# Dense work cut into quarter units, and a rearranged output projection, weight-tile reuse and output stores for the last attention block

A Trainium2 kernel in raw Bass for eight cores, reviewed for correctness before it was run.

## The reference

~~~python
import numpy as np
import jax
import jax.numpy as jnp
def _softmax(x, axis=-1):
    return jax.nn.softmax(x, axis=axis)
def _gelu(x):
    return jax.nn.gelu(x, approximate=True)
def _silu(x):
    return jax.nn.silu(x)
def _sigmoid(x):
    return jax.nn.sigmoid(x)
def _layernorm(x, axis=-1, eps=1e-5):
    m = jnp.mean(x, axis=axis, keepdims=True)
    v = jnp.var(x, axis=axis, keepdims=True)
    return (x - m) / jnp.sqrt(v + eps)
def _scatter_add(tgt, idx, src, axis=0):
    return tgt.at[idx].add(src)
def _segment_sum(src, seg, n):
    return jax.ops.segment_sum(src, seg, n)
kernel_name = 'mk_prb_d1_jaxref_2048_974eb0'
def setup_inputs(seed: int = 0):
    np.random.seed(seed)
    _w = jnp.asarray
    def _L0_attn_setup():
        import jax, jax.numpy as jnp
        import numpy as np
        NUM_HEADS = 16
        WINDOW = 128
        PERSIST = 16
        key = jax.random.key(seed)
        ks = jax.random.split(key, 6)
        B, S, D, L = (2, 2048, 2048, 512)
        sd = 1.0 / np.sqrt(D)
        sl = 1.0 / np.sqrt(L)
        return {'x': jax.random.normal(ks[0], (B, S, D), dtype=jnp.float32), 'Wq': jax.random.normal(ks[1], (D, D), dtype=jnp.float32) * sd, 'Wkv': jax.random.normal(ks[2], (D, L), dtype=jnp.float32) * sd, 'Wk': jax.random.normal(ks[3], (L, D), dtype=jnp.float32) * sl, 'Wv': jax.random.normal(ks[4], (L, D), dtype=jnp.float32) * sl, 'Wo': jax.random.normal(ks[5], (D, D), dtype=jnp.float32) * sd}
    _L0_attn_in = _L0_attn_setup()
    def _L0_ffn_setup():
        import jax, jax.numpy as jnp
        import numpy as np
        B, S, D, DFF = (4, 4096, 2048, 8192)
        CAPACITY_FACTOR = 0.5
        K = int(CAPACITY_FACTOR * S)
        key = jax.random.key(seed)
        ks = jax.random.split(key, 5)
        hidden_states = jax.random.normal(ks[0], (B, S, D), dtype=jnp.float32)
        router_weight = jax.random.normal(ks[1], (D,), dtype=jnp.float32) * 0.02
        router_bias = jnp.zeros((1,), dtype=jnp.float32)
        w1 = jax.random.normal(ks[2], (D, DFF), dtype=jnp.float32) * (1.0 / np.sqrt(D))
        b1 = jnp.zeros((DFF,), dtype=jnp.float32)
        w2 = jax.random.normal(ks[3], (DFF, D), dtype=jnp.float32) * (1.0 / np.sqrt(DFF))
        b2 = jnp.zeros((D,), dtype=jnp.float32)
        return {'hidden_states': hidden_states, 'router_weight': router_weight, 'router_bias': router_bias, 'w1': w1, 'b1': b1, 'w2': w2, 'b2': b2}
    _L0_ffn_in = _L0_ffn_setup()
    _d = {
        "L0_attn_x": _L0_attn_in["x"],
        "L0_attn_Wq": _L0_attn_in["Wq"],
        "L0_attn_Wkv": _L0_attn_in["Wkv"],
        "L0_attn_Wk": _L0_attn_in["Wk"],
        "L0_attn_Wv": _L0_attn_in["Wv"],
        "L0_attn_Wo": _L0_attn_in["Wo"],
        "L0_ffn_router_weight": _L0_ffn_in["router_weight"],
        "L0_ffn_router_bias": _L0_ffn_in["router_bias"],
        "L0_ffn_w1": _L0_ffn_in["w1"],
        "L0_ffn_b1": _L0_ffn_in["b1"],
        "L0_ffn_w2": _L0_ffn_in["w2"],
        "L0_ffn_b2": _L0_ffn_in["b2"],
    }
    _x0 = _d["L0_attn_x"]
    _d["L0_attn_x"] = jax.random.normal(jax.random.fold_in(jax.random.key(seed), 1), (16, 2048, 2048), dtype=_x0.dtype)
    del _x0
    return _d
def reference(L0_attn_x, L0_attn_Wq, L0_attn_Wkv, L0_attn_Wk, L0_attn_Wv, L0_attn_Wo, L0_ffn_router_weight, L0_ffn_router_bias, L0_ffn_w1, L0_ffn_b1, L0_ffn_w2, L0_ffn_b2):
    def _L0_attn_ref(x, Wq, Wkv, Wk, Wv, Wo):
        import jax, jax.numpy as jnp
        import numpy as np
        NUM_HEADS = 16
        WINDOW = 128
        PERSIST = 16
        B, S, D = x.shape
        H = NUM_HEADS
        hd = D // H
        scale = hd ** (-0.5)
        q = (x @ Wq).reshape(B, S, H, hd)
        kv_latent = x @ Wkv
        k = (kv_latent @ Wk).reshape(B, S, H, hd)
        v = (kv_latent @ Wv).reshape(B, S, H, hd)
        qi = jnp.arange(S)[:, None]
        ki = jnp.arange(S)[None, :]
        mask = (ki <= qi) & ((qi - ki < WINDOW) | (ki < PERSIST))
        scores = jnp.einsum('bqhd,bkhd->bhqk', q, k) * scale
        scores = jnp.where(mask[None, None], scores, jnp.finfo(scores.dtype).min)
        attn = jax.nn.softmax(scores, axis=-1)
        out = jnp.einsum('bhqk,bkhd->bqhd', attn, v).reshape(B, S, D)
        return out @ Wo
    def _L0_ffn_ref(hidden_states, router_weight, router_bias, w1, b1, w2, b2):
        import jax, jax.numpy as jnp
        import numpy as np
        B, S, D, DFF = (4, 4096, 2048, 8192)
        CAPACITY_FACTOR = 0.5
        K = int(CAPACITY_FACTOR * S)
        b, s, d = hidden_states.shape
        scores = jnp.einsum('bsd,d->bs', hidden_states, router_weight) + router_bias[0]
        top_scores, indices = jax.lax.top_k(scores, K)
        weights = jax.nn.sigmoid(top_scores)
        selected = jnp.take_along_axis(hidden_states, indices[:, :, None], axis=1)
        h = jax.nn.gelu(jnp.einsum('bkd,df->bkf', selected, w1) + b1)
        processed = jnp.einsum('bkf,fd->bkd', h, w2) + b2
        weighted = processed * weights[:, :, None]
        flat = hidden_states.reshape(b * s, d)
        flat_idx = (indices + jnp.arange(b)[:, None] * s).reshape(-1)
        out = flat.at[flat_idx].add(weighted.reshape(b * K, d))
        return out.reshape(b, s, d)
    x = L0_attn_x
    xn = _layernorm(x, axis=-1)
    x = x + _L0_attn_ref(xn, L0_attn_Wq, L0_attn_Wkv, L0_attn_Wk, L0_attn_Wv, L0_attn_Wo) + _L0_ffn_ref(xn, L0_ffn_router_weight, L0_ffn_router_bias, L0_ffn_w1, L0_ffn_b1, L0_ffn_w2, L0_ffn_b2)
    return x
~~~

## The kernel before

This version passed the check below.

Parts that the change does not touch are left out, as marked.

~~~python
import numpy as np
import ml_dtypes
import concourse.bass as bass
import concourse.mybir as mybir
from concourse.bass_utils import run_bass_kernel_spmd
F32 = mybir.dt.float32
BF16 = mybir.dt.bfloat16
AF = mybir.ActivationFunctionType
ALU = mybir.AluOpType
AX = mybir.AxisListType
BF = ml_dtypes.bfloat16
NCORES = 8
BPC = 2
S = 2048
Dm = 2048
DFF = 8192
L = 512
H = 16
HD = 128
PER = 16
BLK = 512
NB = BPC * S // BLK
BPB = S // BLK
NS = BLK // 128
NIT = NS * H
N_IT = NB * NIT
FB = 1024
NFB = BPC * S // FB
FS = FB // 128
SCALE = float(1.0 / np.sqrt(HD))
NEGBIG = -1.0e30
EPS = 1e-5
RT = 10
KS = 6
RB = 6
KC = 128 + PER
KW = KC + 128
GH = 4
T_WKV, T_WQ, T_WK, T_WV, T_WO, T_W1, T_W2 = 0, 4, 20, 24, 28, 44, 108
N_TILES = 172
N_FT = N_TILES - T_W1
def _build_masks():
    m = np.full((3, 128, KW), NEGBIG, dtype=np.float32)
    r = np.arange(128)[:, None]
    j = np.arange(128)[None, :]
    m[:, :, KC:][:, j <= r] = 0.0
    m[1, :, :128][(j < PER) | (j > r)] = 0.0
    m[2, :, :128][j > r] = 0.0
    m[2, :, 128:KC] = 0.0
    return m.astype(BF)
class Plan:
    def __init__(self):
        self.units = []
        self.index = {}
        self.ring = []
        self.ring_end = []
        self.first_tile = {}
        self.parts = {}
        self.nslots = {}
        self.evac = []
        self.n_evac = {"V": 0, "A": 0}
        for key in [("rw",), ("b1",), ("rb",)] + [("b2", j) for j in range(4)]:
            self.unit(key, "A")
        for u in range(4):
            self.transposes(0, u)
        for fb in range(NFB):
            self.ffn(fb)
        self.ffn_units = len(self.units)
        for p in range(-1, NB + 1):
            self.period(p)
        self.slots = [(p, l) for p in range(-1, NB + 1) for l in range(self.nslots[p])]
        self.base = [(m, sl, pr) for m in range(NB - 1) for sl in range(4) for pr in range(2)]
        self.base += [(NB - 1, sl, pr) for pr in range(2) for sl in range(4)]
    def tiles(self, ids):
        n = len(self.ring)
        self.ring += ids
        self.ring_end += [None] * len(ids)
        return n
    def unit(self, key, engine, n=None):
        g = len(self.units)
        self.units.append(key)
        self.index[key] = g
        self.first_tile[g] = n
        self.n_evac[engine] += 1
        self.evac.append((engine, self.n_evac[engine]))
        return g
    def transposes(self, fb, u):
        self.unit(("tr", fb, u, 0), "V")
        self.unit(("tr", fb, u, 1), "A" if fb == 0 else "V")
    def ffn(self, fb):
        for q in range(4):
            for g in range(4):
                n = self.tiles([T_W1 + (q * 4 + g) * 4 + r for r in range(4)])
                first = q == 0 and g == 0
                order = [(jj, half) for jj in range(4) for half in range(2)]
                if first:
                    order = [(jj, half) for half in range(2) for jj in range(4)]
                for jj, half in order:
                    if fb == 0 and first and (jj, half) == (0, 1):
                        for u in range(4, FS):
                            self.transposes(0, u)
                    self.unit(("f1", fb, q, g * 4 + jj, half), "A", n)
                self.ring_end[n:n + 4] = [len(self.units)] * 4
                if q == 0 and g == 1:
                    self.unit(("gate", fb, 0), "A")
                    self.unit(("gate", fb, 1), "A")
            for sl in range(4):
                n = self.tiles([T_W2 + (q * 4 + sl) * 4 + r for r in range(4)])
                for s in range(FS):
                    self.unit(("f2", fb, q, sl, s), "V", n)
                    i = sl * FS + s
                    if q == 3 and fb + 1 < NFB and i % 3 == 2 and i // 3 < FS:
                        self.transposes(fb + 1, i // 3)
                self.ring_end[n:n + 4] = [len(self.units)] * 4
    def period(self, p):
        todo = []
        def whole(key, engine, n):
            todo.append((self.unit(key, engine, n), 0, 1))
        def halves(key, engine, n):
            g = self.unit(key, engine, n)
            todo.append((g, 0, 2))
            todo.append((g, 1, 2))
        def out(m, subs):
            for sl in range(4):
                n = self.tiles([T_WO + sl * 4 + r for r in range(4)])
                for s in subs:
                    halves(("wo", m, sl, s), "V", n)
                self.ring_end[n:n + 4] = [len(self.units)] * 4
        if 1 <= p < NB:
            out(p - 1, range(NS))
        if p + 1 < NB:
            n = self.tiles([T_WKV + r for r in range(4)])
            for j in range(4):
                halves(("kvl", p + 1, j), "A", n)
            self.ring_end[n:n + 4] = [len(self.units)] * 4
            for g in range(4):
                n = self.tiles([T_WQ + g * 4 + r for r in range(4)])
                for j in range(4):
                    halves(("q", p + 1, g * 4 + j), "V", n)
                self.ring_end[n:n + 4] = [len(self.units)] * 4
            for t in range(4):
                n = self.tiles([T_WK + t])
                for j in range(4):
                    whole(("k", p + 1, t * 4 + j), "A", n)
                self.ring_end[n] = len(self.units)
            for t in range(4):
                n = self.tiles([T_WV + t])
                for s in range(NS):
                    whole(("v", p + 1, t, s), "V", n)
                self.ring_end[n] = len(self.units)
        if p == NB - 1:
            out(p, (0, 1))
        if p == NB:
            out(p - 1, (2, 3))
        cost = {"wo": 8, "kvl": 8, "q": 8, "k": 4, "v": 4}
        if 0 <= p < NB:
            total = sum(cost[self.units[g][0]] for g, _, _ in todo)
            self.nslots[p] = NIT
            done = 0
            for part in todo:
                key = self.units[part[0]]
                c = cost[key[0]]
                first = 2 * H + 5 if key[:2] == ("wo", p) else 0
                l = max(first, min(NIT - 1, int((done + c / 2) * NIT / total)))
                self.parts.setdefault((p, l), []).append(part)
                done += c
        else:
            first = 0 if p < 0 else 4
            l = first - 1
            for part in todo:
                if part[1] == 0:
                    l += 1
                self.parts.setdefault((p, l), []).append(part)
            self.nslots[p] = l + 2
    def finished(self, slot):
        return [g for g, part, of in self.parts.get(slot, []) if part == of - 1]
    def evacuated(self, key):
        return self.evac[self.index[key]]
def build():
    nc = bass.Bass("TRN2", target_bir_lowering=False)
    P = Plan()
    U = P.index
    x_d = nc.dram_tensor("x", [BPC, S, Dm], F32, kind="ExternalInput").ap()
    wq_d = nc.dram_tensor("wq", [Dm, Dm], F32, kind="ExternalInput").ap()
    wkv_d = nc.dram_tensor("wkv", [Dm, L], F32, kind="ExternalInput").ap()
    wk_d = nc.dram_tensor("wk", [L, Dm], F32, kind="ExternalInput").ap()
    wv_d = nc.dram_tensor("wv", [L, Dm], F32, kind="ExternalInput").ap()
    wo_d = nc.dram_tensor("wo", [Dm, Dm], F32, kind="ExternalInput").ap()
    rw_d = nc.dram_tensor("rw", [Dm], F32, kind="ExternalInput").ap()
    rb_d = nc.dram_tensor("rb", [1], F32, kind="ExternalInput").ap()
    w1_d = nc.dram_tensor("w1", [Dm, DFF], F32, kind="ExternalInput").ap()
    b1_d = nc.dram_tensor("b1", [DFF], F32, kind="ExternalInput").ap()
    w2_d = nc.dram_tensor("w2", [DFF, Dm], F32, kind="ExternalInput").ap()
    b2_d = nc.dram_tensor("b2", [Dm], F32, kind="ExternalInput").ap()
    y_d = nc.dram_tensor("y", [BPC, S, Dm], F32, kind="ExternalOutput").ap()
    wt_d = nc.dram_tensor("wt", [N_TILES, 128, 4, 512], BF16).ap()
    xnT_d = nc.dram_tensor("xnT_d", [NB, 128, 16, BLK], BF16).ap()
    acc_d = nc.dram_tensor("acc_d", [NFB, 4, 128, FS, 512], F32).ap()
# ... lines 199 to 201 left out
    def tile_source(t):
# ... lines 203 to 206 left out
        elif t < T_WV:
            w, r, c = wk_d, 0, t - T_WK
        elif t < T_WO:
            w, r, c = wv_d, 0, t - T_WV
        elif t < T_W1:
            w, r, c = wo_d, (t - T_WO) % 4, (t - T_WO) // 4
        elif t < T_W2:
            w, r, c = w1_d, (t - T_W1) % 4, (t - T_W1) // 4
        else:
            q, rest = (t - T_W2) // 16, (t - T_W2) % 16
            w, r, c = w2_d, q * 4 + rest % 4, rest // 4
        return w[r * 512:(r + 1) * 512,
                 c * 512:(c + 1) * 512].rearrange("(c p) n -> p c n", p=128)
    _BASE = 16512
# ... lines 221 to 232 left out
    b2bc = A("b2bc", [128, 4, 512], BF16, o + 3072)
    s0c = A("s0c", [128, NB * NS], F32, o + 7168)
    s1c = A("s1c", [128, NB * NS], F32, o + 7296)
    rstd = A("rstd", [128, NB * NS], F32, o + 7424)
    vareps = A("vareps", [128, NB * NS], F32, o + 7552)
    mhalf = A("mhalf", [128, 1], F32, o + 7680)
    tgate = A("tgate", [128, NB * NS], F32, o + 7712)
    gcol = A("gcol", [128, NB * NS], F32, o + 7840)
    bnst = [A("bnst%d" % j, [128, 24], F32, o + 7968 + 96 * j) for j in range(2)]
    mvar = [A("mvar%d" % j, [128, 2], F32, o + 8160 + 32 * j) for j in range(2)]
# ... lines 243 to 253 left out
    hT = A("hT", [128, 16, FB], BF16, o_hT)
    xnT2 = A("xnT2", [128, 2, 16, BLK], BF16, o_xnT)
    xln = [A("xln%d" % j, [128, Dm], F32, o_ln + 8192 * j) for j in range(2)]
    xn = [A("xn%d" % j, [128, 16, 128], BF16, o_ln + 16384 + 4096 * j) for j in range(2)]
    xn0 = [A("xn0_%d" % j, [128, 16, 128], BF16, o_ln + 4096 * j) for j in range(6)]
    b2stage = A("b2stage", [1, Dm], BF16, o_hT + 28672)
    qT = [A("qT0", [128, H, BLK], BF16, o_ln), A("qT1", [128, H, BLK], BF16, o_acc)]
    vper = [A("vper%d" % j, [128, Dm], BF16, o_ln + 16384 + 4096 * j) for j in range(2)]
    vbuf = A("vbuf", [128, KS, Dm], BF16, o_acc + 16384)
    base = [A("base%d" % j, [128, 2, 512], F32, o_acc + 40960 + 4096 * j)
            for j in range(RB)]
    kbuf = A("kbuf", [128, H, KS, KC], BF16, o_hT)
    kvlatT = A("kvlatT", [128, 4, BLK], BF16, o_hT + 27648)
    kper = [A("kper%d" % j, [128, H, PER], BF16, o_hT + 31744 + 512 * j) for j in range(2)]
    xnT = [A("xnT%d" % j, [128, 16, BLK], BF16, o_xnT + 16384 * j) for j in range(2)]
    ps_f = [nc.alloc_psum_tensor("ps%d" % j, [128, 512], F32) for j in range(8)]
    ps_d, ps_s, ps_p, ps_o = ps_f[0:4], ps_f[4:6], ps_f[6], ps_f[7]
# ... lines 271 to 276 left out
    def sem(name):
        return nc.alloc_semaphore(name)
# ... lines 279 to 291 left out
    v_gate, v_ini, v_b2 = sem("v_gate"), sem("v_ini"), sem("v_b2")
    l_base = [sem("l_base%d" % j) for j in range(RB)]
    st_y = [sem("st_y%d" % j) for j in range(RB)]
    l_xnT = [sem("l_xnT%d" % j) for j in range(2)]
    g_k, v_per = sem("g_k"), sem("v_per")
# ... lines 297 to 301 left out
    def wait_evicted(e, key):
        engine, n = P.evacuated(key)
        e.wait_ge(evac_sem[engine], n)
    def wait_ffn_evicted(e, j):
        g = max(g for g in range(P.ffn_units - 8, P.ffn_units) if g % 8 == j)
        engine, n = P.evac[g]
        e.wait_ge(evac_sem[engine], n)
    def wait_tile(e, n):
        j = n % RT
        if n < N_FT:
            e.wait_ge(lc_ring[j], 16 * (n // RT + 1))
        else:
            e.wait_ge(l_ring[j], 16 * (n // RT + 1 - len(range(j, N_FT, RT))))
    def wait_stored(e, n):
        e.wait_ge(st_ring[n % RT], 16 * (n // RT + 1))
    def wait_x0(e, u):
        e.wait_ge(l_x0[u], 32 if u < 4 else 16)
    def x_rows(fb, u):
        row = fb * FB + u * 128
        return x_d[row // S, row % S:row % S + 128, :]
    def var_unit(fb, u):
        if u < 2:
# ... lines 324 to 326 left out
    def base_n(m, sl, s):
        return P.base.index((m, sl, s // 2))
    def slot_k(n):
        return n % KS
    def window(it):
        t = it // NIT % BPB * NS + it % NIT // H
        return t >= 1, t >= 2
    def columns(it):
        back, first = window(it)
        return slice(0 if back else KC, KW)
    def spread(m):
        return NS * (m + 1) + m // BPB + 1
    def firsts(it):
        return len([i for i in range(GH - 1, it + 1, GH) if window(i)[1]])
    def tensor_program(e):
        def chunk(n, c):
            return ring[(n + c // 4) % RT], c % 4
        def bank_free(g):
            if g >= P.ffn_units + 4:
                engine, n = P.evac[g - 4]
                e.wait_ge(evac_sem[engine], n)
            elif g >= P.ffn_units:
                wait_ffn_evicted(e, g - P.ffn_units)
            elif g >= 8:
                engine, n = P.evac[g - 8]
                e.wait_ge(evac_sem[engine], n)
        def setup():
            e.wait_ge(d_id, 32)
# ... lines 355 to 367 left out
        def transposes(g):
            fb, u, hf = P.units[g][1:]
            bank_free(g)
            if fb == 0:
                e.wait_ge(a_xn, u + 1)
                src = xn0[u % 6]
            else:
                e.wait_ge(v_xn, (fb - 1) * FS + u + 1)
                src = xn[u % 2]
# ... lines 377 to 380 left out
        def gate(g):
            hf = P.units[g][2]
            bank_free(g)
            if g == U["gate", 0, 0]:
# ... lines 385 to 391 left out
        def ffn1(g):
            fb, q, j, half = P.units[g][1:]
            n = P.first_tile[g]
            bank_free(g)
# ... lines 396 to 406 left out
        def ffn2(g):
            fb, q, sl, s = P.units[g][1:]
            n = P.first_tile[g]
            bank_free(g)
# ... lines 411 to 419 left out
        def dense(g, part, parts):
            key = P.units[g]
            kind, m = key[0], key[1]
            ps, n = bank(g), P.first_tile[g]
            if part == 0:
                bank_free(g)
            nk = 4 if kind in ("k", "v") else 16
            c0, c1 = part * nk // parts, (part + 1) * nk // parts
            if kind in ("kvl", "q"):
                if kind == "kvl" and key[2] == 0 and part == 0:
                    e.wait_ge(l_xnT[m % 2], 16 * (m // 2 + 1))
                j = key[2] % 4
                for c in range(c0, c1):
                    if j == 0 and c % 4 == 0:
                        wait_tile(e, n + c // 4)
                    w, cc = chunk(n, c)
                    i = e.matmul(ps[:], w[:, cc, j * 128:(j + 1) * 128],
                                 xnT[m % 2][:, c, :], start=(c == 0), stop=(c == 15))
            elif kind == "k":
                j = key[2] % 4
                if j == 0:
                    wait_tile(e, n)
                    wait_evicted(e, ("kvl", m, 3))
                for c in range(4):
                    i = e.matmul(ps[:], ring[n % RT][:, c, j * 128:(j + 1) * 128],
                                 kvlatT[:, c, :], start=(c == 0), stop=(c == 3))
            elif kind == "v":
                s = key[3]
                if s == 0:
                    wait_tile(e, n)
                for c in range(4):
                    i = e.matmul(ps[:], kvlatT[:, c, s * 128:(s + 1) * 128],
                                 ring[n % RT][:, c, :], start=(c == 0), stop=(c == 3))
            elif kind == "wo":
                sl, s = key[2], key[3]
                if sl == 0 and part == 0:
                    e.wait_ge(a_av, (m * NIT + (s + 1) * H) // GH)
                for c in range(c0, c1):
                    if s % 2 == 0 and c % 4 == 0:
                        wait_tile(e, n + c // 4)
                    w, cc = chunk(n, c)
                    i = e.matmul(ps[:], qT[m % 2][:, c, s * 128:(s + 1) * 128],
                                 w[:, cc, :], start=(c == 0), stop=(c == 15))
            if part == parts - 1:
                i.then_inc(t_d, 1)
        def scores(it):
            m, s, h = it // NIT, it % NIT // H, it % H
            b2 = it % 2
            if it % NIT == 0:
                wait_evicted(e, ("q", m, 15))
                wait_evicted(e, ("k", m, 15))
            if it % NIT == 0:
                e.wait_ge(g_k, spread(m))
            if it >= 2:
                e.wait_ge(a_exp, it - 1)
            else:
                wait_ffn_evicted(e, 4 + b2)
            back, first = window(it)
            q = qT[m % 2][:, h, s * 128:(s + 1) * 128]
            a, b = slot_k(m * NS + s + KS - 1), slot_k(m * NS + s)
            ps = ps_s[b2]
            keys = kbuf[:, h, :, :].rearrange("p s n -> p (s n)")
            if back and a < b:
                i = e.matmul(ps[:, 0:KW], q, keys[:, a * KC:a * KC + KW],
                             start=True, stop=True)
            else:
                if back:
                    e.matmul(ps[:, 0:KC], q, keys[:, a * KC:(a + 1) * KC],
# ... lines 488 to 491 left out
        def transpose_p(it):
            p, j = p_sb[it // GH % 2], it % GH
            e.wait_ge(v_p, it + 1)
            if it >= 1:
                e.wait_ge(a_pT, it)
            else:
                wait_ffn_evicted(e, 6)
            back, first = window(it)
            pT = as_bf(ps_p)
            if back:
                e.transpose(pT[:, 0:128], p[:, j, 0:128], id_bf[:])
            i = e.transpose(pT[:, 128:256], p[:, j, KC:KW], id_bf[:])
            if first and j == GH - 1:
                e.wait_ge(v_fst, firsts(it))
                i = e.transpose(pT[:, 256:384],
                                p_fst[it // GH % 2][:].rearrange("p j n -> p (j n)"), id_bf[:])
            i.then_inc(t_pT, 1)
        def attend(it):
            m, s, h = it // NIT, it % NIT // H, it % H
            if it % NIT == 0:
                wait_evicted(e, ("v", m, 3, NS - 1))
            if it % (NIT * BPB) == 0:
                e.wait_ge(v_per, GH * (m // BPB + 1))
            e.wait_ge(a_pT, it + 1)
            j = it % GH
            if j == 0:
                if it >= GH:
                    e.wait_ge(a_av, it // GH)
                else:
                    wait_ffn_evicted(e, 7)
            back, first = window(it)
            p = pT_sb[it % 2]
            hs = slice(h * 128, (h + 1) * 128)
# ... lines 525 to 528 left out
            i = e.matmul(out, vbuf[:, slot_k(m * NS + s), hs], p[:, 128:256],
                         start=(j == 0 and not back), stop=(j == GH - 1 and not first))
            if first and j == GH - 1:
                for k in range(GH):
                    hs = slice((h - j + k) * 128, (h - j + k + 1) * 128)
# ... lines 534 to 567 left out
        for g in range(U["f1", 0, 0, 3, 1] + 1, P.ffn_units):
            kind = P.units[g][0]
            if kind == "tr":
                transposes(g)
            elif kind == "gate":
                gate(g)
            elif kind == "f1":
                ffn1(g)
            else:
                ffn2(g)
        for p, l in P.slots:
            it = p * NIT + l
            if 0 <= it < N_IT and p >= 0:
                scores(it)
            if 0 <= it - 2 < N_IT and p >= 0:
                transpose_p(it - 2)
            if 0 <= it - 3 < N_IT and p >= 0:
                attend(it - 3)
            for g, part, parts in P.parts.get((p, l), []):
                dense(g, part, parts)
    def vector_program(e):
        e.memset(ones_row[:], 1.0).then_inc(v_set, 1)
# ... lines 590 to 593 left out
        def norm_stats(fb, u, ks=range(4)):
            nonlocal n_bn
            if fb == 0:
                wait_x0(e, u)
            else:
                e.wait_ge(l_x[u % 2], 16 * ((fb - 1) * 4 + u // 2 + 1))
            for k in ks:
                src = acc[:, k, u, :] if fb == 0 else xln[u % 2][:, k * 512:(k + 1) * 512]
                e.bn_stats(bnst[u % 2][:, k * 6:(k + 1) * 6], src).then_inc(v_bn, 1)
                n_bn += 1
# ... lines 604 to 617 left out
        def norm_apply(fb, u):
# ... lines 619 to 622 left out
            elif fb > 1:
                e.wait_ge(t_d, U["tr", fb - 1, u + 6, 1] + 1)
            else:
                e.wait_ge(t_d, U["tr", 0, 7, 1] + 1)
            e.tensor_scalar(xn[u % 2][:], xln[u % 2][:].rearrange("p (c n) -> p c n", n=128),
# ... lines 628 to 661 left out
        def add_ffn2(fb, q, sl, s):
            g = U["f2", fb, q, sl, s]
            r = fb * FS + s
            if q == 0:
                e.wait_ge(v_b2, (fb * 4 + sl) * FS + s + 1)
            else:
                wait_evicted(e, ("f2", fb, q - 1, sl, s))
            e.wait_ge(t_d, g + 1)
# ... lines 670 to 686 left out
        for fb in range(NFB):
            for q in range(4):
                after = q == 3 and fb + 1 < NFB
                for u in range(2 if after else 0):
                    norm_stats(fb + 1, u)
                    norm_var(fb + 1, u)
# ... lines 693 to 711 left out
        def evict(g):
# ... lines 713 to 718 left out
            elif kind == "v":
# ... lines 720 to 723 left out
                if m > 0 and s == 0:
                    e.wait_ge(t_av, (m - 1) * NIT + 2 * H + 4 * t + 4)
                i = e.tensor_copy(vbuf[:, slot_k(m * NS + s), t * 512:(t + 1) * 512], ps[:])
            elif kind == "wo":
                sl, s = key[2], key[3]
                n = base_n(m, sl, s)
                e.wait_ge(l_base[n % RB], 16 * (n // RB + 1))
                i = e.tensor_tensor(base[n % RB][:, s % 2, :], ps[:],
                                    base[n % RB][:, s % 2, :], ALU.add)
# ... lines 733 to 742 left out
        def mask(it):
            m, s = it // NIT, it % NIT // H
            t = (m % BPB) * NS + s
            cols = columns(it)
            ps = ps_s[it % 2]
            e.wait_ge(t_sc, it + 1)
            e.tensor_tensor(ps[:, cols], ps[:, cols], masks_sb[:, min(t, 2), cols],
                            ALU.add).then_inc(v_msk, 1)
        def row_max(it):
# ... lines 752 to 771 left out
        for p, l in P.slots:
            it = p * NIT + l
            for g in before:
                if P.evac[g][0] == "V":
                    evict(g)
            before = P.finished((p, l))
            if p >= 0 and 0 <= it - 1 < N_IT:
                invert(it - 1)
            if p >= 0 and l == 0 and p % BPB == 0 and p < NB:
                persist(p // BPB)
            if p >= 0 and 0 <= it < N_IT:
# ... lines 783 to 789 left out
    def scalar_program(e):
# ... lines 791 to 794 left out
        def setup():
            for key in [("rw",), ("b1",), ("rb",)] + [("b2", j) for j in range(4)]:
# ... lines 797 to 802 left out
                elif key[0] == "rb":
                    i = e.activation(out=rbh[:], in_=ps[:, 0:1], func=AF.Copy, scale=0.5)
                else:
                    i = e.copy(b2bc[:, key[1], :], ps[:])
                i.then_inc(a_d, 1)
# ... lines 808 to 835 left out
        def load_x(fb, u):
            if u >= 2:
                e.wait_ge(v_xn, (fb - 1) * FS + u - 1)
            elif fb > 1:
                e.wait_ge(v_xn, (fb - 2) * FS + u + 7)
            else:
                e.wait_ge(t_d, U["tr", 0, 7, 1] + 1)
            e.dma_start(out=xln[u % 2][:], in_=x_rows(fb, u)).then_inc(l_x[u % 2], 16)
# ... lines 844 to 889 left out
        def evict(g):
            key = P.units[g]
            kind, m = key[0], key[1]
            ps = bank(g)
            e.wait_ge(t_d, g + 1)
            if kind == "kvl":
                i = e.copy(kvlatT[:, key[2], :], ps[:])
            elif kind == "k":
                j = key[2]
                if m > 0:
                    e.wait_ge(t_sc, (m - 1) * NIT + 2 * H + j + 1)
                sk = slot_k(m * NS)
                src = ps[:].rearrange("p (s n) -> p s n", n=128)
                if sk + NS <= KS:
                    i = e.copy(kbuf[:, j, sk:sk + NS, 0:128], src)
                else:
                    e.copy(kbuf[:, j, sk:KS, 0:128], src[:, 0:KS - sk, :])
                    i = e.copy(kbuf[:, j, 0:sk + NS - KS, 0:128], src[:, KS - sk:NS, :])
# ... lines 908 to 917 left out
        def copy_pT(it):
            e.wait_ge(t_pT, it + 1)
            if it >= 2:
                e.wait_ge(t_av, it - 1)
            back, first = window(it)
            cols = slice(0 if back else 128, 384 if first and it % GH == GH - 1 else 256)
            e.copy(pT_sb[it % 2][:, cols], as_bf(ps_p)[:, cols]).then_inc(a_pT, 1)
        def copy_out(it):
            m, s, h = it // NIT, it % NIT // H, it % H
            e.wait_ge(t_av, it + 1)
            e.copy(qT[m % 2][:, h - GH + 1:h + 1, s * 128:(s + 1) * 128],
                   ps_o[:].rearrange("p (j n) -> p j n", n=128)).then_inc(a_av, 1)
        before = []
        for p, l in P.slots:
            it = p * NIT + l
            if p >= 0 and 0 <= it - 2 < N_IT:
                copy_pT(it - 2)
# ... lines 935 to 942 left out
    def sync_program(e):
# ... lines 944 to 956 left out
        for i in range(3):
            e.dma_start(out=masks_sb[:, i, :], in_=masks_d[i]).then_inc(d_mask, 16)
        wait_tile(e, 7)
        for n in range(N_FT):
            wait_tile(e, n)
            e.dma_start(out=wt_d[P.ring[n]], in_=ring[n % RT][:]).then_inc(st_ring[n % RT], 16)
        n_kvl = 0
        for n in range(N_FT, len(P.ring)):
            t = P.ring[n]
            if n - RT < N_FT:
                wait_stored(e, n - RT)
            e.wait_ge(t_d, P.ring_end[n - RT])
            if n < 2 * N_FT:
                wait_stored(e, n - N_FT)
            if n == NFB * N_FT:
                e.wait_ge(c_att, 16 * T_W1)
                e.wait_ge(st_xnT, 16 * NB)
                e.wait_ge(t_d, U["f1", NFB - 1, 3, 15, 1] + 1)
            if t == T_WKV:
                for m in range(NB):
                    if m == 0 and n_kvl == 0 or m == n_kvl + 1:
                        if m >= 2:
                            e.wait_ge(t_d, U["q", m - 2, 15] + 1)
                        e.dma_start(out=xnT[m % 2][:],
                                    in_=xnT_d[m]).then_inc(l_xnT[m % 2], 16)
                n_kvl += 1
            e.dma_start(out=ring[n % RT][:], in_=wt_d[t]).then_inc(l_ring[n % RT], 16)
        for j in range(RB):
            e.wait_ge(st_y[j], 16 * len(range(j, len(P.base), RB)))
    def gpsimd_program(e):
        e.dma_start(out=stg_bf[:], in_=rw_d.rearrange("(p c) -> p c", c=128)
                    ).then_inc(d_small, 16)
        e.dma_start(out=rb_sb[:], in_=rb_d[None, :]).then_inc(d_small, 16)
        e.dma_start(out=b2stage[:], in_=b2_d[None, :]).then_inc(d_small, 16)
        def load_cast(n):
            if n >= RT:
                e.wait_ge(t_d, P.ring_end[n - RT])
                wait_stored(e, n - RT)
            e.dma_start(out=ring[n % RT][:],
                        in_=tile_source(P.ring[n])).then_inc(lc_ring[n % RT], 16)
        def inverse_std(fb, u):
            i = fb * FS + u
            e.wait_ge(v_var, i + 1)
            e.tensor_tensor(rstd[:, i:i + 1], vareps[:, i:i + 1], mhalf[:],
                            ALU.pow).then_inc(g_rstd, 1)
        def store_acc(fb, sl):
            wait_evicted(e, ("f2", fb, 3, sl, FS - 1))
            e.dma_start(out=acc_d[fb, sl], in_=acc[:, sl, :, :]).then_inc(st_acc[sl], 16)
        def load_acc(fb, sl):
            row = fb * FB
            e.wait_ge(st_acc[sl], 16 * fb)
            e.dma_start(out=acc[:, sl, :, :],
                        in_=x_d[row // S, row % S:row % S + FB, sl * 512:(sl + 1) * 512]
                        .rearrange("(s p) n -> p s n", p=128)).then_inc(l_acc[sl], 16)
        e.wait_ge(v_set, 2)
        inverse_std(0, 0)
# ... lines 1013 to 1032 left out
        for fb in range(NFB):
            last = fb + 1 == NFB
            n = RT
            for q in range(3):
                for i in range(8):
                    if fb == 0:
                        while n < min((q * 8 + i + 1) * 4 + RT, 12 * 8 + RT + 4):
                            load_cast(n)
                            n += 1
                    elif fb < 3 and (q, i) < (2, 6):
                        e.wait_ge(t_d, U["f1", fb, q, i * 4, 0] + 1 if i < 4
                                  else U["f2", fb, q, i - 4, 0] + 1)
                        t = next(casts)
                        e.dma_start(out=wt_d[t], in_=tile_source(t)).then_inc(c_att, 16)
# ... lines 1047 to 1051 left out
            casts_of(110)
            if not last:
                inverse_std(fb + 1, 0)
                inverse_std(fb + 1, 1)
            casts_of(122)
            if not last:
                inverse_std(fb + 1, 2)
                inverse_std(fb + 1, 3)
            store_acc(fb, 0)
            casts_of(126)
            if not last:
                inverse_std(fb + 1, 4)
                inverse_std(fb + 1, 5)
            store_acc(fb, 1)
            casts_of(N_FT)
            if not last:
                inverse_std(fb + 1, 6)
                inverse_std(fb + 1, 7)
                load_acc(fb + 1, 0)
            store_acc(fb, 2)
            if not last:
                load_acc(fb + 1, 1)
            store_acc(fb, 3)
            if not last:
                load_acc(fb + 1, 2)
                load_acc(fb + 1, 3)
        for b in range(BPC):
            e.memset(vper[b][:], 0.0).then_inc(g_zero, 1)
        for sl in range(4):
            e.wait_ge(st_acc[sl], 16 * NFB)
        def load_base(n):
            m, sl, pr = P.base[n]
            s = m % 2 * NS + pr * 2
            if n >= RB:
                e.wait_ge(st_y[n % RB], 16 * (n // RB))
            e.dma_start(out=base[n % RB][:],
                        in_=acc_d[m // 2, sl][:, s:s + 2, :]).then_inc(l_base[n % RB], 16)
        def store_y(n):
            m, sl, pr = P.base[n]
            row = m * BLK + pr * 256
            wait_evicted(e, ("wo", m, sl, pr * 2 + 1))
            e.dma_start(out=y_d[row // S, row % S:row % S + 256, sl * 512:(sl + 1) * 512]
                        .rearrange("(s p) n -> p s n", p=128),
                        in_=base[n % RB][:]).then_inc(st_y[n % RB], 16)
        def first_keys(m):
            b = m // BPB
            wait_evicted(e, ("k", m, 15))
            if m % BPB == 0:
                e.tensor_copy(kper[b][:], kbuf[:, :, slot_k(m * NS), 0:PER]).then_inc(g_k, 1)
                e.wait_ge(g_k, spread(m) - NS)
            for s in range(NS):
                e.tensor_copy(kbuf[:, :, slot_k(m * NS + s), 128:KC],
                              kper[b][:]).then_inc(g_k, 1)
        for n in range(RB):
            load_base(n)
        first_keys(0)
        first_keys(1)
        for n in range(len(P.base)):
            store_y(n)
            if n >= 1 and n + RB - 1 < len(P.base):
                load_base(n + RB - 1)
            m = P.base[n][0]
            if m + 2 < NB and P.base[n + 1][0] > m:
                first_keys(m + 2)
    with nc.Block() as block:
        @block.tensor
        def _(e):
            tensor_program(e)
        @block.vector
        def _(e):
            vector_program(e)
        @block.scalar
        def _(e):
            scalar_program(e)
        @block.sync
        def _(e):
            sync_program(e)
        @block.gpsimd
        def _(e):
            gpsimd_program(e)
    return nc
_NC_CACHE = {}
def kernel(L0_attn_x, L0_attn_Wq, L0_attn_Wkv, L0_attn_Wk, L0_attn_Wv, L0_attn_Wo,
           L0_ffn_router_weight, L0_ffn_router_bias, L0_ffn_w1, L0_ffn_b1,
           L0_ffn_w2, L0_ffn_b2):
    x = np.ascontiguousarray(np.asarray(L0_attn_x, dtype=np.float32))
    weights = {
        "wq": np.ascontiguousarray(np.asarray(L0_attn_Wq, dtype=np.float32)),
        "wkv": np.ascontiguousarray(np.asarray(L0_attn_Wkv, dtype=np.float32)),
        "wk": np.ascontiguousarray(np.asarray(L0_attn_Wk, dtype=np.float32)),
        "wv": np.ascontiguousarray(np.asarray(L0_attn_Wv, dtype=np.float32)),
        "wo": np.ascontiguousarray(np.asarray(L0_attn_Wo, dtype=np.float32)),
        "rw": np.ascontiguousarray(np.asarray(L0_ffn_router_weight, dtype=np.float32)),
        "rb": np.ascontiguousarray(np.asarray(L0_ffn_router_bias, dtype=np.float32)),
# ... lines 1146 to 1154 left out
    for c in range(NCORES):
        d = {"x": x[c * BPC:(c + 1) * BPC]}
        d.update(weights)
        in_maps.append(d)
    res = run_bass_kernel_spmd(nc, in_maps, core_ids=list(range(NCORES)))
    return np.concatenate([r["y"] for r in res.results], axis=0)
# ... lines 1161 to 1179 left out
~~~

## The change

The change spreads the dense matmuls more evenly between attention steps by issuing each 16-chunk unit in four parts instead of two. It also shortens the tail. In the last block the third row group of the output projection moves into period 7, as soon as its attention rows exist, so only the fourth is left for period 8. The two weight slices still in the ring are used again there rather than loaded again, and the slice order becomes 3, 2, 0, 1. The last four output tiles are stored one 128-row half at a time, so that half of each store runs before the final matmuls end.

~~~diff
--- before.py
+++ after.py
@@ -58,8 +58,9 @@
         self.parts = {}
         self.nslots = {}
         self.evac = []
         self.n_evac = {"V": 0, "A": 0}
+        self.last_out = {}
         for key in [("rw",), ("b1",), ("rb",)] + [("b2", j) for j in range(4)]:
             self.unit(key, "A")
         for u in range(4):
             self.transposes(0, u)
@@ -69,9 +70,10 @@
         for p in range(-1, NB + 1):
             self.period(p)
         self.slots = [(p, l) for p in range(-1, NB + 1) for l in range(self.nslots[p])]
         self.base = [(m, sl, pr) for m in range(NB - 1) for sl in range(4) for pr in range(2)]
-        self.base += [(NB - 1, sl, pr) for pr in range(2) for sl in range(4)]
+        self.base += [(NB - 1, sl, 0) for sl in range(4)]
+        self.base += [(NB - 1, sl, 1) for sl in (3, 2, 0, 1)]
     def tiles(self, ids):
         n = len(self.ring)
         self.ring += ids
         self.ring_end += [None] * len(ids)
@@ -115,29 +117,30 @@
     def period(self, p):
         todo = []
         def whole(key, engine, n):
             todo.append((self.unit(key, engine, n), 0, 1))
-        def halves(key, engine, n):
+        def quarters(key, engine, n):
             g = self.unit(key, engine, n)
-            todo.append((g, 0, 2))
-            todo.append((g, 1, 2))
-        def out(m, subs):
-            for sl in range(4):
-                n = self.tiles([T_WO + sl * 4 + r for r in range(4)])
+            for i in range(4):
+                todo.append((g, i, 4))
+        def out(m, subs, slices=range(4), kept={}):
+            for sl in slices:
+                n = kept[sl] if sl in kept else self.tiles([T_WO + sl * 4 + r for r in range(4)])
                 for s in subs:
-                    halves(("wo", m, sl, s), "V", n)
+                    quarters(("wo", m, sl, s), "V", n)
                 self.ring_end[n:n + 4] = [len(self.units)] * 4
+                self.last_out[sl] = n
         if 1 <= p < NB:
             out(p - 1, range(NS))
         if p + 1 < NB:
             n = self.tiles([T_WKV + r for r in range(4)])
             for j in range(4):
-                halves(("kvl", p + 1, j), "A", n)
+                quarters(("kvl", p + 1, j), "A", n)
             self.ring_end[n:n + 4] = [len(self.units)] * 4
             for g in range(4):
                 n = self.tiles([T_WQ + g * 4 + r for r in range(4)])
                 for j in range(4):
-                    halves(("q", p + 1, g * 4 + j), "V", n)
+                    quarters(("q", p + 1, g * 4 + j), "V", n)
                 self.ring_end[n:n + 4] = [len(self.units)] * 4
             for t in range(4):
                 n = self.tiles([T_WK + t])
                 for j in range(4):
@@ -149,22 +152,21 @@
                     whole(("v", p + 1, t, s), "V", n)
                 self.ring_end[n] = len(self.units)
         if p == NB - 1:
             out(p, (0, 1))
+            out(p, (2,))
         if p == NB:
-            out(p - 1, (2, 3))
-        cost = {"wo": 8, "kvl": 8, "q": 8, "k": 4, "v": 4}
+            out(p - 1, (3,), (3, 2, 0, 1), {sl: self.last_out[sl] for sl in (2, 3)})
         if 0 <= p < NB:
-            total = sum(cost[self.units[g][0]] for g, _, _ in todo)
+            total = 4 * len(todo)
             self.nslots[p] = NIT
             done = 0
             for part in todo:
                 key = self.units[part[0]]
-                c = cost[key[0]]
-                first = 2 * H + 5 if key[:2] == ("wo", p) else 0
-                l = max(first, min(NIT - 1, int((done + c / 2) * NIT / total)))
+                first = (2 if key[3] < 2 else 3) * H + 5 if key[:2] == ("wo", p) else 0
+                l = max(first, min(NIT - 1, int((done + 2) * NIT / total)))
                 self.parts.setdefault((p, l), []).append(part)
-                done += c
+                done += 4
         else:
             first = 0 if p < 0 else 4
             l = first - 1
             for part in todo:
@@ -451,12 +453,12 @@
                     i = e.matmul(ps[:], kvlatT[:, c, s * 128:(s + 1) * 128],
                                  ring[n % RT][:, c, :], start=(c == 0), stop=(c == 3))
             elif kind == "wo":
                 sl, s = key[2], key[3]
-                if sl == 0 and part == 0:
+                if (sl == 0 or m == NB - 1) and part == 0:
                     e.wait_ge(a_av, (m * NIT + (s + 1) * H) // GH)
                 for c in range(c0, c1):
-                    if s % 2 == 0 and c % 4 == 0:
+                    if (s % 2 == 0 or m == NB - 1) and c % 4 == 0:
                         wait_tile(e, n + c // 4)
                     w, cc = chunk(n, c)
                     i = e.matmul(ps[:], qT[m % 2][:, c, s * 128:(s + 1) * 128],
                                  w[:, cc, :], start=(c == 0), stop=(c == 15))
@@ -980,10 +982,11 @@
                         e.dma_start(out=xnT[m % 2][:],
                                     in_=xnT_d[m]).then_inc(l_xnT[m % 2], 16)
                 n_kvl += 1
             e.dma_start(out=ring[n % RT][:], in_=wt_d[t]).then_inc(l_ring[n % RT], 16)
+        last = [n % RB for n in range(len(P.base) - 4, len(P.base))]
         for j in range(RB):
-            e.wait_ge(st_y[j], 16 * len(range(j, len(P.base), RB)))
+            e.wait_ge(st_y[j], 16 * (len(range(j, len(P.base), RB)) + last.count(j)))
     def gpsimd_program(e):
         e.dma_start(out=stg_bf[:], in_=rw_d.rearrange("(p c) -> p c", c=128)
                     ).then_inc(d_small, 16)
         e.dma_start(out=rb_sb[:], in_=rb_d[None, :]).then_inc(d_small, 16)
@@ -1085,8 +1088,14 @@
             if n >= RB:
                 e.wait_ge(st_y[n % RB], 16 * (n // RB))
             e.dma_start(out=base[n % RB][:],
                         in_=acc_d[m // 2, sl][:, s:s + 2, :]).then_inc(l_base[n % RB], 16)
+        def store_last(n, s):
+            m, sl, pr = P.base[n]
+            row = m * BLK + s * 128
+            wait_evicted(e, ("wo", m, sl, s))
+            e.dma_start(out=y_d[row // S, row % S:row % S + 128, sl * 512:(sl + 1) * 512],
+                        in_=base[n % RB][:, s % 2, :]).then_inc(st_y[n % RB], 16)
         def store_y(n):
             m, sl, pr = P.base[n]
             row = m * BLK + pr * 256
             wait_evicted(e, ("wo", m, sl, pr * 2 + 1))
@@ -1105,15 +1114,20 @@
         for n in range(RB):
             load_base(n)
         first_keys(0)
         first_keys(1)
-        for n in range(len(P.base)):
+        n_last = len(P.base) - 4
+        for n in range(n_last):
             store_y(n)
             if n >= 1 and n + RB - 1 < len(P.base):
                 load_base(n + RB - 1)
             m = P.base[n][0]
             if m + 2 < NB and P.base[n + 1][0] > m:
                 first_keys(m + 2)
+        for sl in range(4):
+            store_last(P.base.index((NB - 1, sl, 1)), 2)
+        for n in range(n_last, len(P.base)):
+            store_last(n, 3)
     with nc.Block() as block:
         @block.tensor
         def _(e):
             tensor_program(e)
~~~

## The check

The check is the build for the chip, then a run in the instruction-level simulator with its race detector on. The run must end, and the outputs must be finite and agree with the reference within bounds. The ways it can end:

A. it passes
B. a data race: two accesses to the same memory (SBUF, PSUM or DRAM) that nothing orders, a PSUM bank conflict among them
C. a semaphore race: a wait that different increments can meet, or an increment or clear that is not ordered with a wait and can change what the wait sees
D. deadlock or hang: instructions wait on each other for ever, whether the build finds the cycle, the simulator stops, or the run times out
E. NaN or inf turns up in an output or on the way
F. wrong values: finite, but they differ from the reference by more than the check allows
G. a read of memory that was never written or still holds another tile's data, or an access out of bounds
H. the build refuses the kernel: no space, an operand or instruction that the hardware rules do not allow, or a check of the builder such as low-precision accumulation
I. the chip stops the program with an error

## The review, before the run

Constants: NB=8, NIT=64, RT=10, RB=6, and 64 entries in `P.base`.

**Weight ring with kept tiles (least trusted).** Let N be the ring length after period 7.
- `out(p, (2,))` puts slice 1 at N-12..N-9, slice 2 at N-8..N-5 and slice 3 at N-4..N-1.
- Period 8 runs slices 3, 2, 0, 1 as units G..G+3. It keeps slices 3 and 2 and appends N..N+7.
- `self.ring_end[n:n + 4]` is rewritten for kept tiles: G+1 for slice 3, G+2 for slice 2.
- The sync loop waits on `P.ring_end[n - RT]`. N and N+1 replace the end of slice 1, already finished. N+2..N+5 replace slice 2 and wait for t_d ≥ G+2. N+6 and N+7 replace the start of slice 3 and wait for G+1.
- Unit G+2 needs N..N+3, released by G+1 units and earlier, so there is no cycle. No kept tile is overwritten before its second read.
- Row group 3 would skip its tile wait on parity; `or m == NB - 1` restores it. No newer load of that slot can count yet, because it waits for that unit's t_d.

**qT reads.** Slice 3 now comes first in period 8, so a wait only at `sl == 0` would be too late. The new condition waits on every unit of the last block: 124 for s=2, 128 for s=3. Iteration 47 is attended at slot 50, and s=2 parts start at slot 386//7 = 55 (floor 53). Iteration 511 is attended at period 8 slot 2, and s=3 starts at slot 4. Concurrent `copy_out` writes touch columns 384:512 while s=2 reads 256:384.

**Slot order and eviction counts.** Period 7 has 64+32+16 = 112 parts, total 448. Slots rise monotonically: m=6 up to 36, s=0/1 from 37 to 54, s=2 from 55 to 63. Evictions therefore follow unit order, as `evac` assumes. `key[3]` is evaluated only for "wo" keys. Period 8 uses slots 4..7 with nslots 9, so the last unit is evicted in slot 8.

**PSUM banks.** `bank_free` still waits for unit g-4. The tightest case is k and v, where four units cost 16 against 11 per slot, so g-4 ends at least one slot earlier. Quarters give c ranges 0–4, 4–8, 8–12 and 12–16, with start only at c=0 and stop at c=15. The Trainium skill's PSUM page says a first matmul clears accumulate bits only in its own bank and quadrants; scores, transposes and attention use other banks.

**Base buffers.** Entries 60..63 are slices 3, 2, 0, 1 in slots 0..3, all four live together.
- `load_base(62)` follows `store_y(57)`, and 63 follows `store_y(58)`. These need evictions (7,1,1) and (7,2,1), which precede every s=2 eviction.
- `load_base(63)` waits st_y[3] ≥ 160, and entries 3..57 give ten stores.
- While `store_last(n, 2)` reads `[:, 0, :]`, the s=3 add writes `[:, 1, :]`: disjoint bytes.

**st_y totals.** Slots 0..3 get ten `store_y` and two `store_last`, 192. The sync wait is 16·(11+1) = 192. Slots 4 and 5 get ten, 160, matching. Two stores may share a semaphore in flight; the skill's DMA page warns about partial counts, but the wait asks for the full sum and no intermediate wait follows.

**Gpsimd order.** The s=2 stores run over slices 0..3 and the s=3 stores over entries 60..63, both in eviction order. The first loop ends at n=59, so `P.base[n + 1]` is in range.

**Shapes and coverage.** Both sides of `store_last` are [128, 512]. Rows 3840 and 3968 map to batch 1, rows 1792 and 1920; together they cover what one `store_y` wrote.

**Earlier periods.** Whole k and v parts keep their slots, because the total cost is unchanged. Quartered units move by at most one slot, and the consumers of the kvl and q units sit much later.

**Numerics.** Accumulation order and dtypes are unchanged.

The remaining risk is in lines not shown, such as the tail of the vector `wo` eviction.

A 93%, B 2%, C 1%, D 2%, E 0.3%, F 0.7%, G 0.4%, H 0.5%, I 0.1%.

Forecast: A.

## The result

The version passed the check. It also gave the right result on a Trainium2 chip.

## An earlier try

An earlier version of this change failed with a data race:

~~~text
RaceCondition: Single-core race (core 0)
READ(qT1_108) without proper synchronization with prior op WRITE(qT1_108) which is Activation instruction #1939, but this READ is only synchronized with Activation instructions through #1938.
Prior Instruction I-44991 : ACT TensorCopy out=[dt.bfloat16@qT1_108_set+6528:[[8192, 128], [512, 4], [1, 128]]] in=[dt.float32@ps7_set:[[512, 128], [1, 512]]]  update:S[a_av]++1
Current Instruction I-32040 :  PE Matmult out=[dt.float32@ps0_set:[[512, 128], [1, 512]]] in=[dt.bfloat16@ring9_52_set:[[2048, 128], [1, 512]], dt.bfloat16@qT1_108_set+6528:[[8192, 128], [1, 128]]] start_tensor_calc=False stop_tensor_calc=False tile_size=(128, 128) tile_position=(0, 0) 
~~~

From that version to this one:

~~~diff
--- before.py
+++ after.py
@@ -448,19 +448,19 @@
             elif kind == "v":
                 s = key[3]
                 if s == 0:
                     wait_tile(e, n)
                 for c in range(4):
                     i = e.matmul(ps[:], kvlatT[:, c, s * 128:(s + 1) * 128],
                                  ring[n % RT][:, c, :], start=(c == 0), stop=(c == 3))
             elif kind == "wo":
                 sl, s = key[2], key[3]
-                if sl == 0 and part == 0:
+                if (sl == 0 or m == NB - 1) and part == 0:
                     e.wait_ge(a_av, (m * NIT + (s + 1) * H) // GH)
                 for c in range(c0, c1):
                     if (s % 2 == 0 or m == NB - 1) and c % 4 == 0:
                         wait_tile(e, n + c // 4)
                     w, cc = chunk(n, c)
                     i = e.matmul(ps[:], qT[m % 2][:, c, s * 128:(s + 1) * 128],
                                  w[:, cc, :], start=(c == 0), stop=(c == 15))
             if part == parts - 1:
                 i.then_inc(t_d, 1)
~~~

## Why

**Attention rows into the output projection.** This is the place the earlier try decides. The try differed in one line: it waited only under `if sl == 0 and part == 0:`. In period 8 the slices run 3, 2, 0, 1, so the units of slices 3 and 2 were reached before any wait for row group 3.

The report fits that slot by slot.
- The offset 6528 in `qT1` is 12·512 + 384, so chunk 12, columns 384:512: heads 12 to 15 of s = 3.
- The ring holds 512 + 8·28 + 7·16 + 32 = 880 tiles after period 7. The kept slice 3 is therefore at 876..879, and tile 879 is in slot 9. `ring9` with chunk offset 0 is c = 12 of slice 3.
- Row group 3 with slice 3 in slot 9, in the last block, is the first unit of period 8.

Chunks 0 to 11 did not race. `attend(508)` starts a new group and has `e.wait_ge(a_av, it // GH)`, so the PE had already seen a_av ≥ 127. Only the last `copy_out`, which raises a_av to 128, was unseen. The PE reaches `attend(511)` in slot 2 and the unit in slot 4, but that distance orders nothing between the PE and ACT.

In this version `if (sl == 0 or m == NB - 1) and part == 0:` guards every unit of the last block. For s = 3 the wait is (448 + 64)/4 = 128, the last increment of 512/4. `attend(511)` comes earlier in the PE's own order, so the wait can be met.

**Kept ring tiles.** The loads of period 8 are tiles 880..887. Tiles 880 and 881 replace 870 and 871 of slice 1, read for the last time in period 7. Tiles 882..885 replace slice 2, and 886 and 887 replace 876 and 877 of slice 3. What holds them is `e.wait_ge(t_d, P.ring_end[n - RT])`, because `self.ring_end[n:n + 4] = [len(self.units)] * 4` also runs for kept tiles. With G the first unit of period 8, the ends become G+1 for slice 3 and G+2 for slice 2. Slices 0 and 1, units G+2 and G+3, read 880..887, whose loads wait for no unit later than G+1, so there is no cycle. If the old ends had stayed, 882..885 could overwrite slice 2 before its second read (not run).

**Waits on fresh tiles.** Row group 3 is odd, so the old test `s % 2 == 0` would have skipped `wait_tile` for slices 0 and 1. Those matmuls could then read a slot still being loaded (not run). `or m == NB - 1` closes this.

**Base buffers and stores.** Entries 60..63 lie in slots 0..3. Each slot receives ten `store_y` and two `store_last`: 12·16 = 192, which is what the sync program waits for with `last.count(j)`. Slots 4 and 5 stop at 160. The s = 2 store reads `base[n % RB][:, 0, :]` while the s = 3 add writes index 1. With the old total of 176, the program's last wait could pass while part of a store was in flight (not run).

**Eviction order.** Period 7 has 112 parts. Slots run to 36 for m = 6, 37 to 54 for s = 0 and 1, and 55 to 63 for s = 2, so units finish in the order in which `evac` numbers them.

**Not settled.** The tail of the vector `wo` eviction is left out above. The pass covers it; the printed lines do not explain it. No run shows each guard taken out alone, apart from the a_av wait.

## On a chip

The version also gave the right result on a Trainium2 chip, so for that run nothing stays open on values. A simulator pass and one good chip run say nothing of speed, so whether quarters and split stores shorten the tail is not shown. That one chip result does not prove the absence of timing-dependent faults rests on general reasoning, and nothing shown tests it.

## The review in hindsight

The deciding step was right: "Slice 3 now comes first in period 8, so a wait only at `sl == 0` would be too late." That is the exact fault of the earlier try, found from the slice order and the condition alone, and the review then closed it with the values 124 and 128.

It placed least trust in the weight ring, while the shown failure came from the qT wait. The ring was worth the worry all the same, and the numbers G+1 and G+2 held.

One thing could be sharper. Beside the wait the review gives slots, "Iteration 511 is attended at period 8 slot 2, and s=3 starts at slot 4". Those show that the wait can be met; they order nothing by themselves. The earlier try had the same slots and raced, so only the a_av wait counts as the ordering.

## What to carry to other kernels

When a loop's order changes, look for every wait that sits under a test for the first item of the old order, such as `sl == 0`, and ask which item now comes first. A gap of a few steps in the issue order does not order two engines; the earlier try raced with `attend(511)` and the reading unit two slots apart. When a buffer is read again instead of reloaded, check that the release count its next writer waits for moves to the second read.
